# A change to a kernel

A Trainium2 kernel in Tile for eight cores. Each change is traced through the code before it is run; then its result is given, and at the end why.

## The inputs

From the reference program:

~~~python
kernel_name = 'mk_adaln_d2_jaxref_r8_11a483'
~~~

The reference program's inputs, by name, type and shape, before any split over the cores:

~~~text
L0_attn_inputs: bfloat16 [8, 1024, 128]
L0_attn_Wq: bfloat16 [128, 32]
L0_attn_Wk: bfloat16 [128, 32]
L0_attn_Wvdown: bfloat16 [128, 32]
L0_attn_Wvup: bfloat16 [32, 128]
L0_ffn_Wg: bfloat16 [128, 128]
L0_ffn_bg: bfloat16 [128]
L0_ffn_We: bfloat16 [8, 128, 128]
L0_ffn_be: bfloat16 [8, 128]
L0_c: bfloat16 [8, 128]
L0_wmod: bfloat16 [128, 768]
L1_attn_Wq: bfloat16 [128, 128]
L1_attn_Wk: bfloat16 [128, 128]
L1_attn_Wv: bfloat16 [128, 128]
L1_attn_Wout: bfloat16 [128, 128]
L1_attn_bout: bfloat16 [128]
L1_ffn_W1: bfloat16 [8, 512, 128]
L1_ffn_b1: bfloat16 [8, 512]
L1_ffn_W2: bfloat16 [8, 128, 512]
L1_ffn_b2: bfloat16 [8, 128]
L1_c: bfloat16 [8, 128]
L1_wmod: bfloat16 [128, 768]
~~~

## The kernel

This version passes the check below.

~~~python
import numpy as np
import concourse.bass as bass
import concourse.tile as tile
from concourse import mybir
F32 = mybir.dt.float32
BF = mybir.dt.bfloat16
F16 = mybir.dt.float16
U32 = mybir.dt.uint32
ALU = mybir.AluOpType
ACTF = mybir.ActivationFunctionType
AX = mybir.AxisListType
ALL8 = ("core_a", "core_b", "hbm")
NEG = -1e30
EPS = 1e-5
def input_shard_spec():
    return {
        "L0_attn_inputs": (ALL8, None, None),
        "L0_c": (ALL8, None),
        "L1_c": (ALL8, None),
        "L1_ffn_W1": (ALL8, None, None),
        "L1_ffn_b1": (ALL8, None),
        "L1_ffn_W2": (ALL8, None, None),
        "L1_ffn_b2": (ALL8, None),
    }
def _constants():
    ident = np.eye(128, dtype=np.float32)
    cmask = np.where(np.arange(128)[None, :] > np.arange(128)[:, None], NEG, 0.0).astype(np.float32)
    iota8 = np.tile(np.arange(8, dtype=np.float32), (128, 1))
    hm = (np.arange(128)[:, None] // 8 == np.arange(16)[None, :]).astype(np.float32)
    return np.concatenate([ident, cmask, iota8, hm], 1).astype(np.float32)
def kernel(tc, ins, outs):
    nc = tc.nc
    out = outs[0]
    V, S, P, T = nc.vector, nc.scalar, nc.gpsimd, nc.tensor
    consts_np = _constants()
    NC = consts_np.shape[1]
    ctab = nc.inline_tensor(consts_np)
    with (
        tc.sbuf_pool(name="w", bufs=1) as w,
        tc.sbuf_pool(name="big", bufs=1) as big,
        tc.sbuf_pool(name="wk", bufs=4) as wk,
        tc.sbuf_pool(name="pp", bufs=4) as pp,
        tc.psum_pool(name="ps", bufs=1) as ps,
    ):
        mode = {"start": True, "n": 0}
        def mt(dt=F32):
            cols = 512 if dt == F32 else 1024
            if mode["start"]:
                mode["n"] += 1
                if mode["n"] % 4:
                    return ps.tile([128, cols], dt, name="mx", tag="mx", bufs=6, offset=4096)
            return ps.tile([128, cols], dt, name="m", tag="m", bufs=2, offset=0)
        S.preload_act_table_set("natural_log_exp_and_others")
        wz = w.tile([128, 512], BF, name="wz")
        V.memset(wz[:], 0.0)
        def warm(n):
            pz0 = mt()
            for _ in range(n):
                T.matmul(pz0[:], lhsT=wz[:, 0:128], rhs=wz[:], start=True, stop=True)
        warm(11)
        x = big.tile([128, 8, 128], BF, name="x")
        cst = w.tile([128, NC], F32, name="cst")
        csil = w.tile([128, 2], BF, name="csil")
        wm = [w.tile([128, 768], BF, name=f"wm{i}") for i in range(2)]
        xin = ins["L0_attn_inputs"][0].rearrange("(c p) d -> p c d", p=128)
        nc.sync.dma_start(out=x[:, 0:4, :], in_=xin[:, 0:4, :])
        nc.scalar.dma_start(out=wm[0][:], in_=ins["L0_wmod"][:])
        nc.sync.dma_start(out=csil[:, 0:1], in_=ins["L0_c"][:].rearrange("a p -> p a"))
        nc.scalar.dma_start(out=cst[:], in_=ctab[:])
        nc.sync.dma_start(out=x[:, 4:8, :], in_=xin[:, 4:8, :])
        nc.sync.dma_start(out=csil[:, 1:2], in_=ins["L1_c"][:].rearrange("a p -> p a"))
        wq0 = w.tile([128, 96], BF, name="wq0")
        nc.gpsimd.dma_start(out=wq0[:, 0:32], in_=ins["L0_attn_Wq"][:])
        nc.gpsimd.dma_start(out=wq0[:, 32:64], in_=ins["L0_attn_Wk"][:])
        nc.gpsimd.dma_start(out=wq0[:, 64:96], in_=ins["L0_attn_Wvdown"][:])
        wvup = w.tile([32, 128], BF, name="wvup")
        nc.gpsimd.dma_start(out=wvup[:], in_=ins["L0_attn_Wvup"][:])
        wgb = w.tile([128, 128], BF, name="wgb")
        nc.sync.dma_start(out=wgb[:], in_=ins["L0_ffn_Wg"][:])
        we = w.tile([128, 8, 128], BF, name="we")
        nc.sync.dma_start(out=we[:], in_=ins["L0_ffn_We"][:].rearrange("e d f -> d e f"))
        bgp = w.tile([128, 128], BF, name="bgp")
        bep = w.tile([128, 128], BF, name="bep")
        P.memset(bgp[:], 0.0)
        P.memset(bep[:], 0.0)
        nc.gpsimd.dma_start(out=bgp[0:1, :], in_=ins["L0_ffn_bg"][:].rearrange("(a b) -> a b", a=1))
        nc.gpsimd.dma_start(out=bep[0:8, :], in_=ins["L0_ffn_be"][:])
        wl1 = w.tile([128, 4, 128], BF, name="wl1")
        for n, k in enumerate(("Wq", "Wk", "Wv", "Wout")):
            nc.sync.dma_start(out=wl1[:, n, :], in_=ins["L1_attn_" + k][:])
        nc.sync.dma_start(out=wm[1][:], in_=ins["L1_wmod"][:])
        bout = w.tile([128, 128], BF, name="bout")
        nc.sync.dma_start(out=bout[:], in_=ins["L1_attn_bout"][:].rearrange("(a b) -> a b", a=1).to_broadcast([128, 128]))
        b2b = w.tile([128, 128], BF, name="b2b")
        nc.sync.dma_start(out=b2b[:], in_=ins["L1_ffn_b2"][:].to_broadcast([128, 128]))
        w1 = w.tile([128, 4, 128], BF, name="w1")
        nc.sync.dma_start(out=w1[:], in_=ins["L1_ffn_W1"][0].rearrange("(n p) h -> p n h", p=128))
        w2 = w.tile([128, 512], BF, name="w2")
        nc.sync.dma_start(out=w2[:], in_=ins["L1_ffn_W2"][0])
        b1 = w.tile([128, 4], BF, name="b1")
        nc.sync.dma_start(out=b1[:], in_=ins["L1_ffn_b1"][:].rearrange("a (n p) -> p (a n)", p=128))
        identf = cst[:, 0:128]
        cmf = cst[:, 128:256]
        iota8 = cst[:, 256:264]
        hmf = cst[:, 264:280]
        identb = w.tile([128, 128], BF, name="identb")
        V.tensor_copy(identb[:], identf)
        identh = w.tile([128, 128], F16, name="identh")
        V.tensor_copy(identh[:], identf)
        cmb = w.tile([128, 128], BF, name="cmb")
        V.tensor_copy(cmb[:], cmf)
        onesb = w.tile([128, 128], BF, name="onesb")
        V.memset(onesb[:], 1.0)
        e0 = w.tile([128, 128], BF, name="e0")
        V.memset(e0[:], 0.0)
        V.memset(e0[0:1, :], 1.0)
        epst = w.tile([128, 1], F32, name="epst")
        V.memset(epst[:], EPS)
        mhalf = w.tile([128, 1], F32, name="mhalf")
        V.memset(mhalf[:], -0.5)
        m8p = w.tile([128, 4, 128], BF, name="m8p")
        P.memset(m8p[:], 0.0)
        def ln_stats(src, n, tag, act):
            mv = wk.tile([128, n, 2], F32, name="mv" + tag)
            for c in range(n):
                st = wk.tile([128, 6], F32, name="st" + tag)
                V.bn_stats(st[:], src(c))
                V.bn_aggr(mv[:, c, :], st[:])
            rs = wk.tile([128, n], F32, name="rs" + tag)
            if act:
                S.activation(rs[:], mv[:, :, 1], ACTF.Ln, bias=epst[:])
                S.activation(rs[:], rs[:], ACTF.Exp, scale=-0.5)
            else:
                P.tensor_scalar(rs[:], mv[:, :, 1], EPS, 1.0, op0=ALU.add, op1=ALU.mult)
                P.tensor_tensor(rs[:], rs[:], mhalf[:, 0:1].to_broadcast([128, n]), op=ALU.pow)
            return mv, rs
        sil = w.tile([128, 2], F32, name="sil")
        sils = w.tile([128, 2, 2], BF, name="sils")
        colm, gate = [], []
        def silu(l):
            sl = slice(l, l + 1)
            S.activation(sil[:, sl], csil[:, sl], ACTF.Exp, scale=-1.0)
            V.tensor_scalar(sil[:, sl], sil[:, sl], 1.0, None, op0=ALU.add)
            V.reciprocal(sil[:, sl], sil[:, sl])
            V.tensor_tensor(sil[:, sl], sil[:, sl], csil[:, sl], op=ALU.mult)
            V.tensor_copy(sils[:, l, 0:1], sil[:, sl])
            V.tensor_tensor(sils[:, l, 1:2], sil[:, sl], sils[:, l, 0:1], op=ALU.subtract)
        def modulation(l):
            pm = mt()
            for n, k in enumerate((0, 1, 3, 4)):
                for j in range(2):
                    T.matmul(pm[:, n:n + 1], lhsT=wm[l][:, 128 * k:128 * k + 128], rhs=sils[:, l, j:j + 1], start=j == 0, stop=j == 1)
            cm = w.tile([128, 4], F32, name=f"colm{l}")
            V.tensor_copy(cm[:, 0:4:2], pm[:, 0:4:2])
            V.tensor_scalar(cm[:, 1:4:2], pm[:, 1:4:2], 1.0, None, op0=ALU.add)
            colm.append(cm)
            silb = w.tile([128, 2, 128], BF, name=f"silb{l}")
            P.tensor_copy(silb[:], sils[:, l, :].rearrange("p (a b) -> p a b", b=1).to_broadcast([128, 2, 128]))
            pg = mt()
            for n, k in enumerate((2, 5)):
                for j in range(2):
                    T.matmul(pg[:, 128 * n:128 * n + 128], lhsT=silb[:, j, :], rhs=wm[l][:, 128 * k:128 * k + 128], start=j == 0, stop=j == 1)
            g = w.tile([128, 256], F32, name=f"gate{l}")
            sg = wk.tile([128, 256], F32, name="sg")
            V.tensor_scalar(sg[:], pg[:, 0:256], 0.0, 2.0, op0=ALU.is_ge, op1=ALU.mult)
            V.tensor_scalar(sg[:], sg[:], -1.0, None, op0=ALU.add)
            V.tensor_tensor(g[:], pg[:, 0:256], sg[:], op=ALU.mult)
            V.scalar_tensor_tensor(g[:], g[:], 0.25, sg[:], op0=ALU.max, op1=ALU.mult)
            gate.append(g)
        silu(0)
        modulation(0)
        wq3 = w.tile([128, 96], F32, name="wq3")
        wk3 = w.tile([128, 96], F32, name="wk3")
        P.tensor_copy(wq3[:].rearrange("p (r d) -> p r d", r=3), wq0[:, 0:32].rearrange("p (r d) -> p r d", r=1).to_broadcast([128, 3, 32]))
        P.tensor_copy(wk3[:].rearrange("p (r d) -> p r d", r=3), wq0[:, 32:64].rearrange("p (r d) -> p r d", r=1).to_broadcast([128, 3, 32]))
        pw0 = mt(BF)
        T.transpose(pw0[0:32, 0:128], wq0[:, 64:96], identb[:])
        wvdT = w.tile([32, 128], BF, name="wvdT")
        V.tensor_copy(wvdT[:], pw0[0:32, 0:128])
        pwc = mt()
        T.matmul(pwc[:, 0:128], lhsT=wvdT[:], rhs=wvup[:], start=True, stop=True)
        wc = w.tile([128, 128], F32, name="wc")
        V.tensor_tensor(wc[:], pwc[:, 0:128], gate[0][:, 0:128], op=ALU.mult)
        hT = big.tile([128, 1024], F32, name="hT")
        Qst = big.tile([96, 1024], BF, name="Qst")
        Kst = big.tile([96, 1024], BF, name="Kst")
        Vh = big.tile([128, 8, 128], BF, name="Vh")
        Vl = big.tile([128, 8, 128], BF, name="Vl")
        def proj_qk(half):
            sl = slice(512 * half, 512 * half + 512)
            mv, rs = ln_stats(lambda c: x[:, 4 * half + c, :], 4, "a", True)
            pt = mt()
            for cc in range(4):
                c = half * 4 + cc
                xn = wk.tile([128, 128], F32, name="xn")
                V.tensor_scalar(xn[:], x[:, c, :], mv[:, cc, 0:1], rs[:, cc:cc + 1], op0=ALU.subtract, op1=ALU.mult)
                T.transpose(pt[:, 128 * cc:128 * cc + 128], xn[:], identf)
            S.activation(hT[:, sl], pt[:], ACTF.Identity, scale=colm[0][:, 1:2], bias=colm[0][:, 0:1])
            pq = mt()
            T.matmul(pq[0:96, :], lhsT=wq3[:], rhs=hT[:, sl], start=True, stop=True)
            S.copy(Qst[:, sl], pq[0:96, :])
            V.tensor_tensor(Qst[32:64, sl], pq[32:64, :], Qst[32:64, sl], op=ALU.subtract)
            pk = mt()
            T.matmul(pk[0:96, :], lhsT=wk3[:], rhs=hT[:, sl], start=True, stop=True)
            S.copy(Kst[:, sl], pk[0:96, :])
            V.tensor_tensor(Kst[64:96, sl], pk[64:96, :], Kst[64:96, sl], op=ALU.subtract)
        def proj_v(half):
            pv = mt()
            for cc in range(4):
                T.matmul(pv[:, 128 * cc:128 * cc + 128], lhsT=hT[:, 512 * half + 128 * cc:512 * half + 128 * cc + 128], rhs=wc[:], start=True, stop=True)
            vhs = Vh[:, 4 * half:4 * half + 4, :].rearrange("p a b -> p (a b)")
            S.copy(vhs, pv[:])
            V.tensor_tensor(Vl[:, 4 * half:4 * half + 4, :].rearrange("p a b -> p (a b)"), pv[:], vhs, op=ALU.subtract)
        vrb = w.tile([128, 7, 128], F32, name="vrb")
        def v_sums():
            pr = mt()
            for b in range(1, 8):
                T.matmul(pr[:, 0:128], lhsT=onesb[:], rhs=Vh[:, b, :], start=b == 1, stop=b == 7)
            V.tensor_copy(vrb[:, 0, :], pr[:, 0:128])
            cs = w.tile([128, 7, 128], F32, name="cs")
            for a, b in ((1, 4), (4, 7)):
                pr = mt()
                T.matmul(pr[:, 0:128 * (b - a)], lhsT=onesb[:], rhs=Vh[:, a:b, :].rearrange("p a b -> p (a b)"), start=True, stop=True)
                S.copy(cs[:, a:b, :].rearrange("p a b -> p (a b)"), pr[:, 0:128 * (b - a)])
            for i in range(1, 7):
                P.tensor_tensor(vrb[:, i, :], vrb[:, i - 1, :], cs[:, i, :], op=ALU.subtract)
        proj_qk(0)
        wgf = w.tile([128, 128], F32, name="wgf")
        P.tensor_copy(wgf[:], wgb[:])
        hm = w.tile([128, 16, 128], BF, name="hm")
        wT = w.tile([128, 4, 128], BF, name="wT")
        boutg = w.tile([128, 128], F32, name="boutg")
        def l1_weights():
            silu(1)
            modulation(1)
            P.tensor_copy(hm[:], hmf.rearrange("p (a b) -> p a b", b=1).to_broadcast([128, 16, 128]))
            pw = mt(BF)
            for n in range(4):
                T.transpose(pw[:, 128 * n:128 * n + 128], wl1[:, n, :], identb[:])
            V.tensor_copy(wT[:, 0:3, :], pw[:, 0:384].rearrange("p (a b) -> p a b", a=3))
            V.tensor_tensor(wT[:, 3, :], pw[:, 384:512], gate[1][:, 0:128], op=ALU.mult)
            P.tensor_tensor(boutg[:], bout[:], gate[1][:, 0:128], op=ALU.mult)
        def ffn_weights():
            pw2 = mt(BF)
            for n in range(4):
                T.transpose(pw2[:, 128 * n:128 * n + 128], w2[:, 128 * n:128 * n + 128], identb[:])
            w2T = w.tile([128, 512], BF, name="w2T")
            V.tensor_copy(w2T[:], pw2[:, 0:512])
            pf = mt()
            for n in range(4):
                T.matmul(pf[:, 0:128], lhsT=w1[:, n, :], rhs=w2T[:, 128 * n:128 * n + 128], start=n == 0, stop=n == 3)
            wf = w.tile([128, 128], BF, name="wf")
            V.tensor_tensor(wf[:], pf[:, 0:128], gate[1][:, 128:256], op=ALU.mult)
            b1b = w.tile([128, 4, 128], BF, name="b1b")
            P.tensor_copy(b1b[:], b1[:].rearrange("p (a b) -> p a b", b=1).to_broadcast([128, 4, 128]))
            pb = mt()
            for n in range(4):
                T.matmul(pb[:, 0:128], lhsT=b1b[:, n, :], rhs=w2T[:, 128 * n:128 * n + 128], start=n == 0, stop=n == 3)
            bff = w.tile([128, 128], F32, name="bff")
            V.tensor_tensor(bff[:], pb[:, 0:128], b2b[:], op=ALU.add)
            P.tensor_tensor(bff[:], bff[:], gate[1][:, 128:256], op=ALU.mult)
            return wf, bff
        SC = float(32 ** -0.5)
        x2 = big.tile([128, 8, 128], F32, name="x2")
        x2b = big.tile([128, 8, 128], F32, name="x2b")
        QT = big.tile([128, 16, 1024], BF, name="QT")
        KT = big.tile([128, 1024], BF, name="KT")
        V1 = big.tile([128, 8, 16, 9], BF, name="V1")
        P.memset(V1[:], 1.0)
        def l0_chunk(i, early):
            def evac(o_, i_):
                if early:
                    S.copy(o_, i_)
                else:
                    V.tensor_copy(o_, i_)
            def evac_mod(o_, i_, sc, bi):
                if early:
                    S.activation(o_, i_, ACTF.Identity, scale=sc, bias=bi)
                else:
                    V.tensor_scalar(o_, i_, sc, bi, op0=ALU.mult, op1=ALU.add)
            qs = slice(128 * i, 128 * i + 128)
            W = 128 * (i + 1)
            S2 = wk.tile([128, 1024], F32, name="S2", bufs=3)
            m = wk.tile([128, 2], F32, name="mx")
            npc = (W + 511) // 512
            for pc in range(npc):
                w0, w1_ = 512 * pc, min(W, 512 * pc + 512)
                n = w1_ - w0
                pS = mt()
                last = pc == npc - 1
                T.matmul(pS[:, 0:n], lhsT=Qst[:, qs], rhs=Kst[:, w0:w1_], start=True, stop=not last)
                if last:
                    T.matmul(pS[:, n - 128:n], lhsT=identb[:], rhs=cmb[:], start=False, stop=True)
                tz = wk.tile([128, 512], BF, name="tz")
                V.tensor_scalar(tz[:, 0:n], pS[:, 0:n], 0.0, NEG, op0=ALU.is_equal, op1=ALU.mult)
                V.tensor_tensor_reduce(S2[:, w0:w1_], in0=pS[:, 0:n], in1=tz[:, 0:n], scale=1.0,
                                       scalar=(-3e38 if pc == 0 else m[:, 0:1]), op0=ALU.add, op1=ALU.max,
                                       accum_out=m[:, pc:pc + 1])
            yield
            mx = m[:, npc - 1:npc]
            nm = wk.tile([128, 1], F32, name="nm")
            V.tensor_scalar(nm[:], mx, -SC, 0.0, op0=ALU.mult, op1=ALU.add)
            l = wk.tile([128, 1], F32, name="l")
            Pr = wk.tile([128, 1024], F16, name="Pr", bufs=3)
            S.activation(Pr[:, 0:W], S2[:, 0:W], ACTF.Exp, scale=SC, bias=nm[:], accum_out=l[:])
            f = wk.tile([128, 1], F32, name="f")
            P.tensor_scalar(f[:], mx, -1e29, 1.0, op0=ALU.is_lt, op1=ALU.mult)
            if i < 7:
                l2 = wk.tile([128, 1], F32, name="l2")
                P.tensor_scalar(l2[:], f[:], float(1024 - W), l[:], op0=ALU.mult, op1=ALU.add)
                l = l2
            yield
            pt = mt(F16)
            for b in range(i + 1):
                T.transpose(pt[:, 128 * b:128 * b + 128], Pr[:, 128 * b:128 * b + 128], identh[:])
            PT = wk.tile([128, 1024], F16, name="PT", bufs=3)
            evac(PT[:, 0:W], pt[:, 0:W])
            yield
            pa = mt()
            for b in range(i + 1):
                T.matmul(pa[:, 0:128], lhsT=PT[:, 128 * b:128 * b + 128], rhs=Vh[:, b, :], start=b == 0, stop=False)
                T.matmul(pa[:, 0:128], lhsT=PT[:, 128 * b:128 * b + 128], rhs=Vl[:, b, :], start=False, stop=b == i)
            rl = wk.tile([128, 1], F32, name="rl")
            V.reciprocal(rl[:], l[:])
            x1 = wk.tile([128, 128], F32, name="x1")
            if i < 7:
                A = wk.tile([128, 128], F32, name="A")
                V.scalar_tensor_tensor(A[:], vrb[:, i, :], f[:], pa[:, 0:128], op0=ALU.mult, op1=ALU.add)
                V.scalar_tensor_tensor(x1[:], A[:], rl[:], x[:, i, :], op0=ALU.mult, op1=ALU.add)
            else:
                V.scalar_tensor_tensor(x1[:], pa[:, 0:128], rl[:], x[:, i, :], op0=ALU.mult, op1=ALU.add)
            yield
            mv, rs = ln_stats(lambda c: x1[:], 1, "b", early)
            xn = wk.tile([128, 128], F32, name="xn2")
            V.tensor_scalar(xn[:], x1[:], mv[:, 0, 0:1], rs[:], op0=ALU.subtract, op1=ALU.mult)
            pt = mt()
            T.transpose(pt[:, 0:128], xn[:], identf)
            h2 = wk.tile([128, 128], F32, name="h2")
            evac_mod(h2[:], pt[:, 0:128], colm[0][:, 3:4], colm[0][:, 2:3])
            h2b = wk.tile([128, 128], BF, name="h2b")
            P.tensor_copy(h2b[:], h2[:])
            yield
            pl = mt()
            T.matmul(pl[:, 0:128], lhsT=h2[:], rhs=wgf[:], start=True, stop=False)
            T.matmul(pl[:, 0:128], lhsT=e0[:], rhs=bgp[:], start=False, stop=True)
            mx8 = wk.tile([128, 8], F32, name="mx8")
            V.max(mx8[:], pl[:, 0:128])
            ix8 = wk.tile([128, 8], U32, name="ix8")
            V.max_index(ix8[:], mx8[:], pl[:, 0:128])
            ng = wk.tile([128, 1], F32, name="ng")
            V.tensor_scalar(ng[:], mx8[:, 0:1], -1.0, 0.0, op0=ALU.mult, op1=ALU.add)
            je = wk.tile([128, 128], F32, name="je")
            pz = wk.tile([128, 1], F32, name="pz")
            S.activation(je[:], pl[:, 0:128], ACTF.Exp, bias=ng[:], accum_out=pz[:])
            pr_ = wk.tile([128, 1], F32, name="pr_")
            V.reciprocal(pr_[:], pz[:])
            V.tensor_single_scalar(ix8[:, 0:1], ix8[:, 0:1], 7, op=ALU.bitwise_and)
            ixf = wk.tile([128, 1], F32, name="ixf")
            V.tensor_copy(ixf[:], ix8[:, 0:1])
            m8 = wk.tile([128, 8], F32, name="m8")
            V.tensor_scalar(m8[:], iota8, ixf[:], pr_[:], op0=ALU.is_equal, op1=ALU.mult)
            yield
            mp = m8p[:, i % 4, :]
            P.tensor_copy(mp[:, 0:8], m8[:])
            pmt = mt(BF)
            T.transpose(pmt[:, 0:128], mp, identb[:])
            m8T = wk.tile([128, 128], BF, name="m8T")
            evac(m8T[:], pmt[:, 0:128])
            gm = wk.tile([128, 8, 128], BF, name="gm")
            for hf in range(2):
                pg = mt()
                T.matmul(pg[:], lhsT=h2b[:], rhs=we[:, 4 * hf:4 * hf + 4, :].rearrange("p a b -> p (a b)"), start=True, stop=True)
                V.tensor_tensor(gm[:, 4 * hf:4 * hf + 4, :], pg[:].rearrange("p (a b) -> p a b", a=4),
                                m8[:, 4 * hf:4 * hf + 4].rearrange("p (a b) -> p a b", b=1).to_broadcast([128, 4, 128]),
                                op=ALU.mult)
            yield
            py = mt()
            for e in range(8):
                T.matmul(py[:, 0:128], lhsT=identb[:], rhs=gm[:, e, :], start=e == 0, stop=False)
            T.matmul(py[:, 0:128], lhsT=m8T[:], rhs=bep[:], start=False, stop=True)
            yg = wk.tile([128, 128], F32, name="yg")
            V.scalar_tensor_tensor(yg[:], py[:, 0:128], 0.0, gate[0][:, 128:256], op0=ALU.max, op1=ALU.mult)
            V.tensor_tensor(x2[:, i, :], yg[:], x1[:], op=ALU.add)
            P.tensor_tensor(x2b[:, i, :], x2[:, i, :], boutg[:], op=ALU.add)
            yield
            mv, rs = ln_stats(lambda c: x2[:, i, :], 1, "c", early)
            xb = wk.tile([128, 128], BF, name="xb")
            V.tensor_scalar(xb[:], x2[:, i, :], mv[:, 0, 0:1], rs[:], op0=ALU.subtract, op1=ALU.mult)
            ptb = mt(BF)
            T.transpose(ptb[:, 0:128], xb[:], identb[:])
            hb = wk.tile([128, 128], BF, name="hb")
            evac_mod(hb[:], ptb[:, 0:128], colm[1][:, 1:2], colm[1][:, 0:1])
            yield
            pqk = mt()
            T.matmul(pqk[:, 0:128], lhsT=wT[:, 0, :], rhs=hb[:], start=True, stop=True)
            T.matmul(pqk[:, 128:256], lhsT=wT[:, 1, :], rhs=hb[:], start=True, stop=True)
            T.matmul(pqk[:, 256:384], lhsT=hb[:], rhs=wT[:, 2, :], start=True, stop=True)
            qb = wk.tile([128, 128], BF, name="qb")
            evac(qb[:], pqk[:, 0:128])
            evac(KT[:, qs], pqk[:, 128:256])
            evac(V1[:, i, :, 0:8], pqk[:, 256:384].rearrange("p (h d) -> p h d", h=16))
            for eng, h0 in ((V, 0), (P, 10)):
                h1 = 10 if h0 == 0 else 16
                eng.tensor_tensor(QT[:, h0:h1, qs], qb[:].rearrange("p (a b) -> p a b", a=1).to_broadcast([128, h1 - h0, 128]), hm[:, h0:h1, :], op=ALU.mult)
        SC1 = float(8 ** -0.5)
        mine = big.tile([128, 8, 128], BF, name="mine")
        def exps(pS):
            Pt = pp.tile([128, 1024], BF, name="Pt")
            S.activation(Pt[:], pS[:], ACTF.Exp, scale=SC1)
            return Pt
        def tail(i, acc, co, last):
            a3 = acc[:, co:co + 144].rearrange("p (h d) -> p h d", h=16)
            r16 = wk.tile([128, 16], F32, name="r16")
            V.reciprocal(r16[:], a3[:, :, 8])
            an = wk.tile([128, 16, 8], BF, name="an")
            V.tensor_tensor(an[:], a3[:, :, 0:8], r16[:].rearrange("p (a b) -> p a b", b=1).to_broadcast([128, 16, 8]), op=ALU.mult)
            pt = mt(BF)
            T.transpose(pt[:, 0:128], an[:].rearrange("p a b -> p (a b)"), identb[:])
            aT = wk.tile([128, 128], BF, name="aT")
            V.tensor_copy(aT[:], pt[:, 0:128])
            py = mt()
            T.matmul(py[:, 0:128], lhsT=aT[:], rhs=wT[:, 3, :], start=True, stop=True)
            x3 = wk.tile([128, 128], F32, name="x3")
            V.tensor_tensor(x3[:], py[:, 0:128], x2b[:, i, :], op=ALU.add)
            mv, rs = ln_stats(lambda c: x3[:], 1, "d", last)
            x3b = wk.tile([128, 128], F32, name="x3b")
            P.tensor_tensor(x3b[:], x3[:], bff[:], op=ALU.add)
            xb = wk.tile([128, 128], BF, name="xb2")
            V.tensor_scalar(xb[:], x3[:], mv[:, 0, 0:1], rs[:], op0=ALU.subtract, op1=ALU.mult)
            ptb = mt(BF)
            T.transpose(ptb[:, 0:128], xb[:], identb[:])
            hb = wk.tile([128, 128], BF, name="hb2")
            V.tensor_scalar(hb[:], ptb[:, 0:128], colm[1][:, 3:4], colm[1][:, 2:3], op0=ALU.mult, op1=ALU.add)
            pz_ = mt()
            T.matmul(pz_[:, 0:128], lhsT=hb[:], rhs=wf[:], start=True, stop=True)
            V.tensor_tensor(mine[:, i, :], pz_[:, 0:128], x3b[:], op=ALU.add)
        def gather(c0, c1):
            n = c1 - c0
            ev = big.tile([128, 8, n * 128], BF, name=f"every{c0}")
            mh = mine[:, c0:c1, :].rearrange("p a b -> p (a b)")
            with tc.collective(replica_groups=[list(range(8))], shared_outs=[ev[:]], sems=1) as cc:
                (recv,) = cc.sems
                inc = cc.remote_dma_broadcast_einops(ev[:], mh, remote_sem=recv, repeat="R p f -> S p R f")
                cc.wait_inc(recv, inc, acquire=[ev[:]])
            for c in range(n):
                nc.sync.dma_start(out=out[:, 128 * (c0 + c):128 * (c0 + c) + 128, :].rearrange("r p d -> p r d"),
                                  in_=ev[:, :, 128 * c:128 * c + 128])
        accs = {}
        pend = []
        done = {}
        def pv(t):
            qc, kc, h0, Pt = t
            acc, co, first = accs[qc]
            for jj in range(8):
                h = h0 + jj
                st = accs["fresh"].pop(id(acc), False)
                T.matmul(acc[:, co + 9 * h:co + 9 * h + 9], lhsT=Pt[:, 128 * jj:128 * jj + 128], rhs=V1[:, kc, h, :],
                         start=st, stop=done[qc] == 15 and jj == 7, skip_group_check=True)
            done[qc] += 1
            if done[qc] == 16:
                finish_chunk(qc)
        accs["fresh"] = {}
        def finish_chunk(qc):
            tail(qc, accs[qc][0], accs[qc][1], qc == 7)
            if qc in (2, 5):
                gather(qc - 2, qc + 1)
            elif qc > 5:
                gather(qc, qc + 1)
        def open_acc(qcs):
            acc = ps.tile([128, 512], F32, name="acc", tag="acc", bufs=2, offset=12288)
            accs["fresh"][id(acc)] = True
            for n, qc in enumerate(qcs):
                accs[qc] = (acc, 144 * n, n == 0)
                done[qc] = 0
        def unit(u):
            qc, kc, h0 = u
            pS = ps.tile([128, 1024], F32, name="pS", tag="S", bufs=2, offset=4096)
            for jj in range(2):
                T.matmul(pS[:, 512 * jj:512 * jj + 512], lhsT=KT[:, 128 * kc:128 * kc + 128],
                         rhs=QT[:, h0 + 4 * jj:h0 + 4 * jj + 4, 128 * qc:128 * qc + 128], start=True, stop=True)
            Pt = exps(pS)
            pend.append((qc, kc, h0, Pt))
            if len(pend) > 2:
                pv(pend.pop(0))
        queue = []
        def arrive(t):
            if t < 6:
                pairs = [(q, t) for q in range(t)] + [(t, k) for k in range(t + 1)]
            elif t == 7:
                pairs = [(q, k) for q in range(6) for k in (6, 7)]
                pairs += [(q, k) for q in (6, 7) for k in range(8)]
            else:
                pairs = []
            queue.extend((q, k, h0) for q, k in pairs for h0 in (0, 8))
        def drain(n):
            while n and queue:
                u = queue.pop(0)
                if u == (0, 0, 0):
                    open_acc((0, 1, 2))
                if u[0] == 3 and 3 not in accs:
                    open_acc((3, 4, 5))
                if u[0] in (6, 7) and u[0] not in accs:
                    open_acc((u[0],))
                unit(u)
                n -= 1
        gens = {i: l0_chunk(i, i < 3) for i in range(8)}
        NST, D = 10, 3
        for step in range(D * 7 + NST):
            for i in range(8):
                if 0 <= step - D * i < NST:
                    next(gens[i], None)
                    if step - D * i == NST - 1:
                        arrive(i)
            if step == 0:
                proj_qk(1)
            elif step == 1:
                proj_v(0)
                proj_v(1)
                v_sums()
            elif step == 3:
                l1_weights()
            elif step == NST - 1:
                mode["start"] = False
            if step >= NST - 1:
                drain(3)
        wf, bff = ffn_weights()
        drain(10 ** 6)
        while pend:
            pv(pend.pop(0))
~~~

## The check

Each version is built for the chip and then run in the instruction-level simulator with its race detector on. The run must end, and the outputs must be finite and agree with the reference within bounds. A version can fail by a data race, a semaphore race, a deadlock, NaN or inf, wrong values, a read of memory that it has not written, or a refusal by the build. The simulator fills memory that was never written with NaN and refuses most reads of bytes that still belong to an earlier tile. Tile gives a tile its slot at its first write; tiles of one tag take their slots in the order in which the code first writes them, while other ready work may be reordered; a deadlock over slots is found when the kernel is built.

## Change 1, to the kernel above

~~~diff
--- before.py
+++ after.py
@@ -1,3 +1,4 @@
+import heapq
 import numpy as np
 import concourse.bass as bass
 import concourse.tile as tile
@@ -106,9 +107,9 @@
         identb = w.tile([128, 128], BF, name="identb")
         V.tensor_copy(identb[:], identf)
         identh = w.tile([128, 128], F16, name="identh")
-        V.tensor_copy(identh[:], identf)
+        S.copy(identh[:], identf)
         cmb = w.tile([128, 128], BF, name="cmb")
-        V.tensor_copy(cmb[:], cmf)
+        S.copy(cmb[:], cmf)
         onesb = w.tile([128, 128], BF, name="onesb")
         V.memset(onesb[:], 1.0)
         e0 = w.tile([128, 128], BF, name="e0")
@@ -119,7 +120,6 @@
         mhalf = w.tile([128, 1], F32, name="mhalf")
         V.memset(mhalf[:], -0.5)
         m8p = w.tile([128, 4, 128], BF, name="m8p")
-        P.memset(m8p[:], 0.0)
         def ln_stats(src, n, tag, act):
             mv = wk.tile([128, n, 2], F32, name="mv" + tag)
             for c in range(n):
@@ -155,7 +155,7 @@
             V.tensor_scalar(cm[:, 1:4:2], pm[:, 1:4:2], 1.0, None, op0=ALU.add)
             colm.append(cm)
             silb = w.tile([128, 2, 128], BF, name=f"silb{l}")
-            P.tensor_copy(silb[:], sils[:, l, :].rearrange("p (a b) -> p a b", b=1).to_broadcast([128, 2, 128]))
+            V.tensor_copy(silb[:], sils[:, l, :].rearrange("p (a b) -> p a b", b=1).to_broadcast([128, 2, 128]))
             pg = mt()
             for n, k in enumerate((2, 5)):
                 for j in range(2):
@@ -169,8 +169,8 @@
             gate.append(g)
         silu(0)
         modulation(0)
-        wq3 = w.tile([128, 96], F32, name="wq3")
-        wk3 = w.tile([128, 96], F32, name="wk3")
+        wq3 = w.tile([128, 96], BF, name="wq3")
+        wk3 = w.tile([128, 96], BF, name="wk3")
         P.tensor_copy(wq3[:].rearrange("p (r d) -> p r d", r=3), wq0[:, 0:32].rearrange("p (r d) -> p r d", r=1).to_broadcast([128, 3, 32]))
         P.tensor_copy(wk3[:].rearrange("p (r d) -> p r d", r=3), wq0[:, 32:64].rearrange("p (r d) -> p r d", r=1).to_broadcast([128, 3, 32]))
         pw0 = mt(BF)
@@ -186,7 +186,9 @@
         Kst = big.tile([96, 1024], BF, name="Kst")
         Vh = big.tile([128, 8, 128], BF, name="Vh")
         Vl = big.tile([128, 8, 128], BF, name="Vl")
-        def proj_qk(half):
+        hh = big.tile([128, 1024], BF, name="hh")
+        hl = big.tile([128, 1024], BF, name="hl")
+        def norm_t(half):
             sl = slice(512 * half, 512 * half + 512)
             mv, rs = ln_stats(lambda c: x[:, 4 * half + c, :], 4, "a", True)
             pt = mt()
@@ -195,13 +197,19 @@
                 xn = wk.tile([128, 128], F32, name="xn")
                 V.tensor_scalar(xn[:], x[:, c, :], mv[:, cc, 0:1], rs[:, cc:cc + 1], op0=ALU.subtract, op1=ALU.mult)
                 T.transpose(pt[:, 128 * cc:128 * cc + 128], xn[:], identf)
-            S.activation(hT[:, sl], pt[:], ACTF.Identity, scale=colm[0][:, 1:2], bias=colm[0][:, 0:1])
+            S.activation(hh[:, sl], pt[:], ACTF.Identity, scale=colm[0][:, 1:2], bias=colm[0][:, 0:1])
+            V.tensor_scalar(hT[:, sl], pt[:], colm[0][:, 1:2], colm[0][:, 0:1], op0=ALU.mult, op1=ALU.add)
+            V.tensor_tensor(hl[:, sl], hT[:, sl], hh[:, sl], op=ALU.subtract)
+        def proj_qk(half):
+            sl = slice(512 * half, 512 * half + 512)
             pq = mt()
-            T.matmul(pq[0:96, :], lhsT=wq3[:], rhs=hT[:, sl], start=True, stop=True)
+            pk = mt()
+            T.matmul(pq[0:96, :], lhsT=wq3[:], rhs=hh[:, sl], start=True, stop=False)
+            T.matmul(pk[0:96, :], lhsT=wk3[:], rhs=hh[:, sl], start=True, stop=False)
+            T.matmul(pq[0:96, :], lhsT=wq3[:], rhs=hl[:, sl], start=False, stop=True)
+            T.matmul(pk[0:96, :], lhsT=wk3[:], rhs=hl[:, sl], start=False, stop=True)
             S.copy(Qst[:, sl], pq[0:96, :])
             V.tensor_tensor(Qst[32:64, sl], pq[32:64, :], Qst[32:64, sl], op=ALU.subtract)
-            pk = mt()
-            T.matmul(pk[0:96, :], lhsT=wk3[:], rhs=hT[:, sl], start=True, stop=True)
             S.copy(Kst[:, sl], pk[0:96, :])
             V.tensor_tensor(Kst[64:96, sl], pk[64:96, :], Kst[64:96, sl], op=ALU.subtract)
         def proj_v(half):
@@ -224,7 +232,6 @@
                 S.copy(cs[:, a:b, :].rearrange("p a b -> p (a b)"), pr[:, 0:128 * (b - a)])
             for i in range(1, 7):
                 P.tensor_tensor(vrb[:, i, :], vrb[:, i - 1, :], cs[:, i, :], op=ALU.subtract)
-        proj_qk(0)
         wgf = w.tile([128, 128], F32, name="wgf")
         P.tensor_copy(wgf[:], wgb[:])
         hm = w.tile([128, 16, 128], BF, name="hm")
@@ -240,7 +247,7 @@
             V.tensor_copy(wT[:, 0:3, :], pw[:, 0:384].rearrange("p (a b) -> p a b", a=3))
             V.tensor_tensor(wT[:, 3, :], pw[:, 384:512], gate[1][:, 0:128], op=ALU.mult)
             P.tensor_tensor(boutg[:], bout[:], gate[1][:, 0:128], op=ALU.mult)
-        def ffn_weights():
+        def ffn_weights(fw):
             pw2 = mt(BF)
             for n in range(4):
                 T.transpose(pw2[:, 128 * n:128 * n + 128], w2[:, 128 * n:128 * n + 128], identb[:])
@@ -259,14 +266,13 @@
             bff = w.tile([128, 128], F32, name="bff")
             V.tensor_tensor(bff[:], pb[:, 0:128], b2b[:], op=ALU.add)
             P.tensor_tensor(bff[:], bff[:], gate[1][:, 128:256], op=ALU.mult)
-            return wf, bff
+            fw[0], fw[1] = wf, bff
         SC = float(32 ** -0.5)
         x2 = big.tile([128, 8, 128], F32, name="x2")
         x2b = big.tile([128, 8, 128], F32, name="x2b")
         QT = big.tile([128, 16, 1024], BF, name="QT")
         KT = big.tile([128, 1024], BF, name="KT")
         V1 = big.tile([128, 8, 16, 9], BF, name="V1")
-        P.memset(V1[:], 1.0)
         def l0_chunk(i, early):
             def evac(o_, i_):
                 if early:
@@ -296,10 +302,10 @@
                 V.tensor_tensor_reduce(S2[:, w0:w1_], in0=pS[:, 0:n], in1=tz[:, 0:n], scale=1.0,
                                        scalar=(-3e38 if pc == 0 else m[:, 0:1]), op0=ALU.add, op1=ALU.max,
                                        accum_out=m[:, pc:pc + 1])
-            yield
             mx = m[:, npc - 1:npc]
             nm = wk.tile([128, 1], F32, name="nm")
             V.tensor_scalar(nm[:], mx, -SC, 0.0, op0=ALU.mult, op1=ALU.add)
+            yield
             l = wk.tile([128, 1], F32, name="l")
             Pr = wk.tile([128, 1024], F16, name="Pr", bufs=3)
             S.activation(Pr[:, 0:W], S2[:, 0:W], ACTF.Exp, scale=SC, bias=nm[:], accum_out=l[:])
@@ -329,10 +335,10 @@
                 V.scalar_tensor_tensor(x1[:], A[:], rl[:], x[:, i, :], op0=ALU.mult, op1=ALU.add)
             else:
                 V.scalar_tensor_tensor(x1[:], pa[:, 0:128], rl[:], x[:, i, :], op0=ALU.mult, op1=ALU.add)
-            yield
             mv, rs = ln_stats(lambda c: x1[:], 1, "b", early)
             xn = wk.tile([128, 128], F32, name="xn2")
             V.tensor_scalar(xn[:], x1[:], mv[:, 0, 0:1], rs[:], op0=ALU.subtract, op1=ALU.mult)
+            yield
             pt = mt()
             T.transpose(pt[:, 0:128], xn[:], identf)
             h2 = wk.tile([128, 128], F32, name="h2")
@@ -349,6 +355,7 @@
             V.max_index(ix8[:], mx8[:], pl[:, 0:128])
             ng = wk.tile([128, 1], F32, name="ng")
             V.tensor_scalar(ng[:], mx8[:, 0:1], -1.0, 0.0, op0=ALU.mult, op1=ALU.add)
+            yield
             je = wk.tile([128, 128], F32, name="je")
             pz = wk.tile([128, 1], F32, name="pz")
             S.activation(je[:], pl[:, 0:128], ACTF.Exp, bias=ng[:], accum_out=pz[:])
@@ -359,9 +366,9 @@
             V.tensor_copy(ixf[:], ix8[:, 0:1])
             m8 = wk.tile([128, 8], F32, name="m8")
             V.tensor_scalar(m8[:], iota8, ixf[:], pr_[:], op0=ALU.is_equal, op1=ALU.mult)
-            yield
             mp = m8p[:, i % 4, :]
             P.tensor_copy(mp[:, 0:8], m8[:])
+            yield
             pmt = mt(BF)
             T.transpose(pmt[:, 0:128], mp, identb[:])
             m8T = wk.tile([128, 128], BF, name="m8T")
@@ -382,10 +389,10 @@
             V.scalar_tensor_tensor(yg[:], py[:, 0:128], 0.0, gate[0][:, 128:256], op0=ALU.max, op1=ALU.mult)
             V.tensor_tensor(x2[:, i, :], yg[:], x1[:], op=ALU.add)
             P.tensor_tensor(x2b[:, i, :], x2[:, i, :], boutg[:], op=ALU.add)
-            yield
             mv, rs = ln_stats(lambda c: x2[:, i, :], 1, "c", early)
             xb = wk.tile([128, 128], BF, name="xb")
             V.tensor_scalar(xb[:], x2[:, i, :], mv[:, 0, 0:1], rs[:], op0=ALU.subtract, op1=ALU.mult)
+            yield
             ptb = mt(BF)
             T.transpose(ptb[:, 0:128], xb[:], identb[:])
             hb = wk.tile([128, 128], BF, name="hb")
@@ -414,26 +421,34 @@
             V.reciprocal(r16[:], a3[:, :, 8])
             an = wk.tile([128, 16, 8], BF, name="an")
             V.tensor_tensor(an[:], a3[:, :, 0:8], r16[:].rearrange("p (a b) -> p a b", b=1).to_broadcast([128, 16, 8]), op=ALU.mult)
+            yield
             pt = mt(BF)
             T.transpose(pt[:, 0:128], an[:].rearrange("p a b -> p (a b)"), identb[:])
             aT = wk.tile([128, 128], BF, name="aT")
             V.tensor_copy(aT[:], pt[:, 0:128])
+            yield
             py = mt()
             T.matmul(py[:, 0:128], lhsT=aT[:], rhs=wT[:, 3, :], start=True, stop=True)
             x3 = wk.tile([128, 128], F32, name="x3")
             V.tensor_tensor(x3[:], py[:, 0:128], x2b[:, i, :], op=ALU.add)
             mv, rs = ln_stats(lambda c: x3[:], 1, "d", last)
             x3b = wk.tile([128, 128], F32, name="x3b")
-            P.tensor_tensor(x3b[:], x3[:], bff[:], op=ALU.add)
+            P.tensor_tensor(x3b[:], x3[:], fw[1][:], op=ALU.add)
             xb = wk.tile([128, 128], BF, name="xb2")
             V.tensor_scalar(xb[:], x3[:], mv[:, 0, 0:1], rs[:], op0=ALU.subtract, op1=ALU.mult)
+            yield
             ptb = mt(BF)
             T.transpose(ptb[:, 0:128], xb[:], identb[:])
             hb = wk.tile([128, 128], BF, name="hb2")
             V.tensor_scalar(hb[:], ptb[:, 0:128], colm[1][:, 3:4], colm[1][:, 2:3], op0=ALU.mult, op1=ALU.add)
+            yield
             pz_ = mt()
-            T.matmul(pz_[:, 0:128], lhsT=hb[:], rhs=wf[:], start=True, stop=True)
+            T.matmul(pz_[:, 0:128], lhsT=hb[:], rhs=fw[0][:], start=True, stop=True)
             V.tensor_tensor(mine[:, i, :], pz_[:, 0:128], x3b[:], op=ALU.add)
+            if i in (2, 5):
+                gather(i - 2, i + 1)
+            elif i > 5:
+                gather(i, i + 1)
         def gather(c0, c1):
             n = c1 - c0
             ev = big.tile([128, 8, n * 128], BF, name=f"every{c0}")
@@ -461,11 +476,9 @@
                 finish_chunk(qc)
         accs["fresh"] = {}
         def finish_chunk(qc):
-            tail(qc, accs[qc][0], accs[qc][1], qc == 7)
-            if qc in (2, 5):
-                gather(qc - 2, qc + 1)
-            elif qc > 5:
-                gather(qc, qc + 1)
+            g = tail(qc, accs[qc][0], accs[qc][1], qc == 7)
+            for dt in TAIL:
+                at(clock["t"] + dt, lambda: next(g, None))
         def open_acc(qcs):
             acc = ps.tile([128, 512], F32, name="acc", tag="acc", bufs=2, offset=12288)
             accs["fresh"][id(acc)] = True
@@ -482,48 +495,59 @@
             pend.append((qc, kc, h0, Pt))
             if len(pend) > 2:
                 pv(pend.pop(0))
-        queue = []
-        def arrive(t):
-            if t < 6:
-                pairs = [(q, t) for q in range(t)] + [(t, k) for k in range(t + 1)]
-            elif t == 7:
-                pairs = [(q, k) for q in range(6) for k in (6, 7)]
-                pairs += [(q, k) for q in (6, 7) for k in range(8)]
-            else:
-                pairs = []
-            queue.extend((q, k, h0) for q, k in pairs for h0 in (0, 8))
-        def drain(n):
-            while n and queue:
-                u = queue.pop(0)
-                if u == (0, 0, 0):
-                    open_acc((0, 1, 2))
-                if u[0] == 3 and 3 not in accs:
-                    open_acc((3, 4, 5))
-                if u[0] in (6, 7) and u[0] not in accs:
-                    open_acc((u[0],))
-                unit(u)
-                n -= 1
-        gens = {i: l0_chunk(i, i < 3) for i in range(8)}
-        NST, D = 10, 3
-        for step in range(D * 7 + NST):
-            for i in range(8):
-                if 0 <= step - D * i < NST:
-                    next(gens[i], None)
-                    if step - D * i == NST - 1:
-                        arrive(i)
-            if step == 0:
-                proj_qk(1)
-            elif step == 1:
-                proj_v(0)
-                proj_v(1)
-                v_sums()
-            elif step == 3:
-                l1_weights()
-            elif step == NST - 1:
-                mode["start"] = False
-            if step >= NST - 1:
-                drain(3)
-        wf, bff = ffn_weights()
-        drain(10 ** 6)
-        while pend:
-            pv(pend.pop(0))
+        heap = []
+        clock = {"t": 0.0, "seq": 0}
+        TAIL = (0.0, 1.2, 2.4, 5.0, 6.2)
+        EARLY = (0.0, 1.4, 2.2, 3.0, 5.2, 6.2, 7.2, 8.2, 10.0, 12.5, 13.5)
+        LATE = (0.0, 3.8, 5.6, 7.0, 10.6, 11.8, 14.0, 15.8, 18.0, 21.0, 22.2)
+        T0 = 15.5
+        START = (0.0, 2.0, 4.5, 11.0, 24.0, 38.0, 54.0, 67.0)
+        UNIT = 0.95
+        def at(t, fn):
+            clock["seq"] += 1
+            heapq.heappush(heap, (t, clock["seq"], fn))
+        def run():
+            while heap:
+                t, _, fn = heapq.heappop(heap)
+                clock["t"] = t
+                fn()
+        pairs = []
+        for t in range(6):
+            pairs += [(q, t) for q in range(t)] + [(t, k) for k in range(t + 1)]
+        pairs += [(q, k) for q in range(6) for k in (6, 7)]
+        pairs += [(q, k) for q in (6, 7) for k in range(8)]
+        units = [(q, k, h0) for q, k in pairs for h0 in (0, 8)]
+        def issue(u):
+            if u[0] not in accs:
+                open_acc({0: (0, 1, 2), 3: (3, 4, 5)}.get(u[0], (u[0],)))
+            unit(u)
+            if u == units[-1]:
+                while pend:
+                    pv(pend.pop(0))
+        fw = {}
+        norm_t(0)
+        proj_qk(0)
+        P.memset(m8p[:], 0.0)
+        at(0.1, lambda: norm_t(1))
+        at(0.2, lambda: proj_v(0))
+        at(0.3, lambda: proj_v(1))
+        at(0.4, v_sums)
+        at(6.0, l1_weights)
+        at(6.1, lambda: P.memset(V1[:], 1.0))
+        at(9.0, lambda: proj_qk(1))
+        for i in range(8):
+            g = l0_chunk(i, i < 2)
+            for dt in (EARLY if i < 2 else LATE):
+                at(START[i] + dt, lambda g=g: next(g, None))
+        region = []
+        def steady():
+            mode["start"] = False
+            m = tc.manual_schedule(engines={mybir.EngineType.PE, mybir.EngineType.Activation})
+            m.__enter__()
+            region.append(m)
+        at(T0 - 0.01, steady)
+        at(T0 + 10.0, lambda: ffn_weights(fw))
+        for n, u in enumerate(units):
+            at(T0 + UNIT * n, lambda u=u: issue(u))
+        run()
+        region[0].__exit__(None, None, None)
~~~

### Trace

**1. Hunks in order.**
- `import heapq`.
- `identh` and `cmb` are copied by ScalarE.
- The memset of `m8p` moves to after `proj_qk(0)`.
- `silb` is copied by VectorE.
- `wq3` and `wk3` become BF.
- New `hh` and `hl` (BF, 1024 columns). `norm_t` is split out of `proj_qk`, and q and k are each a two-matmul sum.
- The early `proj_qk(0)` call goes away.
- `ffn_weights(fw)` fills a dict.
- The `V1` memset moves to time 6.1.
- In `l0_chunk`, yields move and one is added, so `pl` now lives across a yield.
- `tail` becomes a generator, reads `fw` and calls `gather` itself.
- `finish_chunk` schedules tail pieces.
- `arrive`, `drain` and the step loop are replaced by a heap of timed events, with a `manual_schedule` region over PE and Activation from 15.49.

**2. Early copies and memsets.** ScalarE copies from `cst` (SBUF, F32) to F16 and BF SBUF tiles, which is legal. `P.memset(m8p[:], 0.0)` is traced before `run()`, hence before any `mp` write. `silb` is read from `sils`, which `silu(l)` wrote. No new reader precedes its writer here.

**3. The split projection.** `pq` and `pk` are separate `mt()` tiles, so in separate banks. Each has `start=True` first and `start=False, stop=True` second. The interleaving pq, pk, pq, pk cannot clear the other's bits, because the Trainium skill's PSUM page limits the `first_mm` clear to one bank. All four operands are BF. `hl = hT - hh` is written in `norm_t` before `proj_qk` reads it. The VectorE subtracts into `Qst` and `Kst` take one PSUM input and one SBUF input each. `hT` is still written in full: `norm_t(0)` directly, `norm_t(1)` at 0.1, before `proj_v` at 0.2 and 0.3. Values stay close to those of the fp32 product. This hunk closes.

**4. Do the generator pieces match the time tables?** `l0_chunk` now yields after `nm`, `l2`, `PT`, `xn`, `h2b`, `ng`, `mp`, `gm`, `xb` and `hb`. That is 10 yields and 11 pieces. `EARLY` and `LATE` have 11 entries each. `tail` has 4 yields, so 5 pieces, and `TAIL` has 5 entries. The lambda in `finish_chunk` closes over a per-call `g`, and the chunk lambdas bind `g=g`. Counts agree, and no piece is lost.

**5. Prerequisites of the chunk pieces.** Chunk 0 piece 0 at 0.0 needs half 0 of `Qst` and `Kst`, written by `proj_qk(0)` before the heap runs. Its piece 3 at 3.0 needs `Vh`, `Vl` and `vrb`, which come by 0.4. Piece 8 at 10.0 needs `boutg`, and `l1_weights` is at 6.0. Piece 10 at 13.5 needs `V1`'s ones, set at 6.1. Chunk 4 starts at 24.0 and needs half 1 from `proj_qk(1)` at 9.0. All are traced earlier.

**6. `pl` across the yield.** For chunk 2, `pl` opens at 4.5+11.8 = 16.3 and `je` reads it at 4.5+14.0 = 18.5. By then `mode["start"]` is False, so `mt()` has 2 slots. In between, chunk 3 takes `pt` at 16.6 and `pa` at 18.0. With `pl` holding one slot, `pa` can take the slot that VectorE frees when it evacuates `pt`, if slots come from a free pool. If slots rotated strictly, `pa` on in-order PE would wait for `je`, which ScalarE reaches only after the exps of intervening units. The printed lines do not show strict rotation, so this stays a possibility only.

**7. PSUM regions at the change of mode.** The `mx` tag covers bytes 4096 to 16384, and `S` and `acc` lie over it. Chunk 0 reads its last `pl` at 7.2, and chunk 1 at 9.2. No `mx` tile opened before 15.49 has a later-traced use after the first `pS` at 15.5. No straddling tile is found.

**8. What replaced the gate on units?** Earlier, `arrive(i)` ran after chunk i's last `next`, and only then did units naming chunk i enter the queue. Now the only gate is the clock: `at(T0 + UNIT * n, lambda u=u: issue(u))`. Program order is heap order, so each unit's time must lie after the last piece of every chunk it names. `KT[:, qs]`, `V1[:, i, :, 0:8]` and `QT[:, h0:h1, qs]` are written only in piece 10.

Piece 10 times:
- chunk 0: 0+13.5 = 13.5
- chunk 1: 2+13.5 = 15.5
- chunk 2 (`LATE`, since `i < 2` is false): 4.5+22.2 = 26.7
- chunk 3: 11+22.2 = 33.2
- chunk 4: 24+22.2 = 46.2
- chunk 5: 60.2
- chunk 6: 76.2
- chunk 7: 89.2

**9. Unit times by hand.** For group t there are 2t+1 pairs, each giving two units, so group t begins at n = 2t² and time 15.5 + 1.9t².
- t=0: n=0, 15.5, after 13.5.
- t=1: n=2, 17.4, after 15.5.
- t=2: n=8, 15.5+0.95·8 = 23.1, before 26.7.
- t=3: n=18, 32.6, before 33.2.
- t=4: n=32, 45.9, before 46.2.
- t=5: n=50, 63.0, after 60.2.
- the k=6,7 pairs: n=72, 83.9 for (0,6), after 76.2; but (0,7) at n=74, 85.8, is before 89.2.

**10. Follow unit n=8.** It is u = (0, 2, 0). `unit` issues a matmul with `lhsT=KT[:, 256:384]`. Only chunks 0 and 1 have written `KT`, columns 0:256. The columns 256:384 have no traced writer until chunk 2's piece 10 at 26.7. Can reordering rescue it? The read is traced first, so the later `evac(KT[:, qs], ...)` is ordered after it as a write after a read. Nothing makes the matmul wait for that write. Units for q=2 follow at n=12, 26.9, after 26.7, so `QT` for chunk 2 is safe; `KT` is not. `KT` sits in `big` with one buffer and no memset, so those bytes were never written. The simulator holds NaN there.

**11. Remaining places.** `fw` is filled at 25.5, while the first `tail` needs 16 done units of q=0, beyond n=72. `gather` follows the last `mine` write of each group. `V1` was memset in full, so a premature `V1` read would be finite but wrong. `hh` and `hl` add 4 KiB per partition, which is small.

**12. Weighing.** The premature `KT` read at unit 8 is certain on every schedule, because it is fixed by traced order. It recurs at groups 3, 4 and chunk 7. The slot wait of step 6 is only possible. The forecast is failure by a read of never-written memory in `KT[:, 256:384]`.

Verdict before the run: it reads memory that it has not written, or goes out of bounds (chance of passing: 4 in 100).

### Result

The version read memory that it had not written, or went out of bounds.

~~~text
concourse.bass_interp.WorkerFailure: Worker process crashed during simulation: 1 (exit code 1), 2 (exit code 1), 3 (exit code 1), 4 (exit code 1), 5 (exit code 1), 6 (exit code 1), 7 (exit code 1), 8 (exit code 1)
Worker 1 raised RuntimeError: Attempt to read data for sbuf tensor KT_245 (id: 57) accessed memory that's uninitialized
(The other workers' errors are in this exception's `raised`, and on stderr.)
~~~

## Trying a fix

Steps 8 to 10 found it: `KT_245` is `KT`, first read unwritten by unit 8 at 23.1, before chunk 2's piece 10 at 26.7. Step 9's late chunks 3, 4 and 7 share the slip; earlier `START` times and `EARLY` for chunk 2 mend all four.

~~~diff
--- before.py
+++ after.py
@@ -502,5 +502,5 @@
         LATE = (0.0, 3.8, 5.6, 7.0, 10.6, 11.8, 14.0, 15.8, 18.0, 21.0, 22.2)
         T0 = 15.5
-        START = (0.0, 2.0, 4.5, 11.0, 24.0, 38.0, 54.0, 67.0)
+        START = (0.0, 2.0, 4.5, 9.0, 23.5, 38.0, 54.0, 62.0)
         UNIT = 0.95
         def at(t, fn):
@@ -538,5 +538,5 @@
         for i in range(8):
             g = l0_chunk(i, i < 2)
-            for dt in (EARLY if i < 2 else LATE):
+            for dt in (EARLY if i < 3 else LATE):
                 at(START[i] + dt, lambda g=g: next(g, None))
         region = []
~~~

Chunks 2, 3, 4 and 7 now end at 18.0, 31.2, 45.7 and 84.2, before their first units at 23.1, 32.6, 45.9 and 85.8; the others already did. The main risk is a slot deadlock inside the manual region, hidden so far. From T0 on, at most one other `mt()` tile opens while a `pl` waits for `je`, so two slots suffice even in strict rotation. The collectives under `manual_schedule` remain untested. Chance of passing: 77 in 100.

The patched version passed the check.

The pass confirms that no read now meets unwritten memory, and that the build found no slot deadlock with the collectives traced inside the manual region. It was not run on a chip. The patch cures the fault by moving writers earlier, and keeps the timetable. It gives chunk 2 the closer `EARLY` times and starts chunks 3, 4 and 7 sooner. No gate ties units to chunks: chunk 4 ends only 0.2 before unit 32. Neither hunk was tested alone.

## Why change 1 failed

Tile records dependencies from accesses as they are traced, so a read waits only for writes traced before it. A later write cannot rescue it, since that write is itself ordered after the read. In the kernel before the change, `arrive(i)` put units in the queue only after chunk i's last `next`, so the order held whatever the pace.

A chip would be harmed: the matmul would take stale SBUF bytes as keys and the scores would be wrong (not run).

The trace in hindsight. The forecast before the first run was right. Steps 8 to 10 decided it, and their times hold on a recount. Units 9, 10 and 11 (24.05, 25.0, 25.95) were early too, as were 18, 32, 74 and 75.

One clause of step 8 is too wide: `V1[:, i, :, 0:8]` is not written only in piece 10, since the memset at 6.1 writes it too, as step 11 says.

Step 6 rested on unseen slot behaviour and left a deadlock open. The failing version reached the simulator, so the build found no slot deadlock in it, with its own times, and the failed run was not hiding one, as the text on the fix suggests. In the patched version chunk 2's `pl` (10.7 to 11.7) precedes the change of mode. Chunk 3's (20.8 to 23.0) still crosses a yield after it, with no other `mt()` tile between, so that pass does not settle how slots are chosen. The split product of step 3 also stands in the patched version.

To carry over. When a dependency-driven queue is replaced by a timetable that fixes trace order, compute for every consumer whether its time follows the last write of each chunk it names, the key chunk as well as the query chunk.
